# A change to a kernel

A Trainium2 kernel in raw Bass. Each change is traced through the code before it is run; then its result is given, and at the end why.

## The inputs

From the reference program:

~~~python
kernel_name = 'mk_adaln_d2_jaxref_r8_31ac50'
~~~

The reference program's inputs, by name, type and shape:

~~~text
L0_attn_q: float32 [8, 256, 128]
L0_attn_W_query: float32 [16, 128, 8]
L0_attn_W_key: float32 [16, 128, 8]
L0_attn_W_val: float32 [16, 128, 8]
L0_attn_W_out: float32 [16, 8, 128]
L0_ffn_gate_w: float32 [32, 128]
L0_ffn_expert_gate: float32 [32, 64, 128]
L0_ffn_expert_up: float32 [32, 64, 128]
L0_ffn_expert_down: float32 [32, 128, 64]
L0_ffn_shared_gate_w: float32 [64, 128]
L0_ffn_shared_up_w: float32 [64, 128]
L0_ffn_shared_down_w: float32 [128, 64]
L0_c: float32 [8, 128]
L0_wmod: float32 [128, 768]
L1_attn_Wqkv: float32 [128, 384]
L1_attn_bqkv: float32 [384]
L1_attn_Wln: float32 [128, 128]
L1_attn_bln: float32 [128]
L1_ffn_gamma_x: float32 [128]
L1_ffn_gamma_slot: float32 [128]
L1_ffn_slot_embeds: float32 [8, 64, 128]
L1_ffn_w1: float32 [128, 512]
L1_ffn_w2: float32 [512, 128]
L1_c: float32 [8, 128]
L1_wmod: float32 [128, 768]
~~~

## The kernel

This version passes the check below. Parts that the changes do not touch are left out, as marked.

~~~python
from contextlib import ExitStack
import numpy as np
import concourse.bass as bass
from concourse import mybir
F32 = mybir.dt.float32
F32R = mybir.dt.float32r
ALU = mybir.AluOpType
ACT = mybir.ActivationFunctionType
AX = mybir.AxisListType
P = 128
B, S, D = 8, 256, 128
TB = S // P
TILES = B * TB
H, DK = 16, 8
HB = 4
HG = H // HB
STACK = P // HB
M_ROW = 3 * DK
E, I = 32, 64
# ... lines 20 to 22 left out
SB = 2
N2 = SB * S
SLOTS = 512
SC = SLOTS // P
# ... lines 27 to 29 left out
ATTN_SCALE = float(1.0 / np.sqrt(DK))
L0A, L0F, L1A, L1F = range(4)
# ... lines 32 to 38 left out
def norm_vector_stats(nc, dve, s, name, x_tiles, stats, mv, n):
    k = len(x_tiles)
    for t, x in enumerate(x_tiles):
        nc.vector.bn_stats(stats[:, t, :], x).then_inc(s[name + "_stats"], 1)
    nc.vector.drain()
    for t in range(k):
        nc.vector.bn_aggr(mv[:, t, :], stats[:, t, :]).then_inc(s[name + "_mv"], 1)
# ... lines 46 to 51 left out
def norm_vector_apply(nc, dve, s, name, x_tiles, mv, rstd, h0, n):
    dve.wait_ge(s[name + "_rstd"], n + 1)
    for t, x in enumerate(x_tiles):
        nc.vector.tensor_scalar(h0[:, t, :], x, mv[:, t, 0:1], rstd[:, t:t + 1],
                                ALU.subtract, ALU.mult).then_inc(s[name + "_h0"], 1)
NORM_SEMS = ["stats", "mv", "veps", "rstd", "h0"]
def network(nc, A, out, phases=4):
    with ExitStack() as ctx:
        def sb(name, shape, dt=F32):
            return ctx.enter_context(nc.sbuf_tensor(name, shape, dt))
        def sems(prefix, names, own=ctx):
# ... lines 63 to 66 left out
        T = {}
        T["x"] = sb("x", [P, TILES, D])
        T["ident"] = sb("ident", [P, P])
        T["ones"] = sb("ones", [P, P])
        T["ones_r"] = sb("ones_r", [P, P], F32R)
        T["mod"] = sb("mod", [P, 4, 3, B])
        T["neg_half"] = sb("neg_half", [P, 8])
        T["half"] = sb("half", [P, 8])
        T["eps"] = sb("eps", [P, 8])
        T["rows"] = sb("rows", [P, 5])
        T["wq"] = sb("wq", [P, H, DK])
# ... lines 78 to 83 stand in the diff
        T["wqk_lo"] = sb("wqk_lo", [P, 2, HG, P], F32R)
        T["gate_t"] = sb("gate_t", [P, E])
        T["gu_hi"] = sb("gu_hi", [P, 2, EP, P], F32R)
        T["gu_lo"] = sb("gu_lo", [P, 2, EP, P], F32R)
        T["down"] = sb("down", [P, EP, P])
        T["sh_hi"] = sb("sh_hi", [P, 2, I], F32R)
        T["sh_lo"] = sb("sh_lo", [P, 2, I], F32R)
        T["sh_down"] = sb("sh_down", [I, P])
        T["sel"] = sb("sel", [2 * E, EP, P], F32R)
        T["wqkv"] = sb("wqkv", [P, 3 * D])
# ... lines 94 to 117 left out
def prepare(nc, ctx, T, A, sb, sems):
    with ExitStack() as own:
        def tmp(name, shape, dt=F32):
            return own.enter_context(nc.sbuf_tensor("p_" + name, shape, dt))
# ... lines 122 to 130 left out
        ct = tmp("ct", [P, 2, B])
        wmod = tmp("wmod", [P, 2, 6 * D])
        slot = tmp("slot", [P, SC, D])
        slot_sq = tmp("slot_sq", [P, SC, D])
        slot_n = tmp("slot_n", [P, SC, D])
        ss = tmp("ss", [P, SC])
# ... lines 137 to 149 stand in the diff
            @block.sync
            def _(sp):
                sp.dma_start(c[:, 0, :], A["L0_c"]).then_inc(s["small"], 16)
                sp.dma_start(c[:, 1, :], A["L1_c"]).then_inc(s["small"], 16)
                sp.dma_start(wmod[:, 0, :], A["L0_wmod"]).then_inc(s["small"], 16)
                sp.dma_start(wmod[:, 1, :], A["L1_wmod"]).then_inc(s["small"], 16)
# ... lines 156 to 161 left out
            def _(pool):
# ... lines 163 to 170 left out
                nc.gpsimd.memset(sel0[:, :, :, :], 0.0).then_inc(s["sel0"], 1)
                pool.wait_ge(s["sel0"], 1)
                nc.gpsimd.affine_select(out=sel0[:, :, :, :], in_=sel0[:, :, :, :], compare_op=ALU.not_equal, fill=1.0,
                                        base=0, pattern=[[-2, EP], [-1, 2], [0, I]], channel_multiplier=1).then_inc(s["sel0"], 1)
                pool.wait_ge(s["sel0"], 2)
                nc.gpsimd.affine_select(out=sel0[:, :, :, :], in_=sel0[:, :, :, :], compare_op=ALU.not_equal, fill=1.0,
# ... lines 177 to 182 stand in the diff
            def _(act):
                act.dma_start(T["rows"][:, :], A["rows"]).then_inc(s["wqkv"], 16)
                act.dma_start(T["wq"][:, :, :], A["L0_attn_W_query"].rearrange("h d k -> d h k")).then_inc(s["wqkv"], 16)
                act.dma_start(T["wk"][:, :, :], A["L0_attn_W_key"].rearrange("h d k -> d h k")).then_inc(s["wqkv"], 16)
                act.dma_start(T["wv"][:, :, :], A["L0_attn_W_val"].rearrange("h d k -> d h k")).then_inc(s["wqkv"], 16)
                act.dma_start(T["wo"][:, :], A["L0_attn_W_out"].rearrange("h k e -> (h k) e")).then_inc(s["wqkv"], 16)
# ... lines 189 to 202 left out
                for n, (k, r) in enumerate(rounds):
                    act.wait_ge(s["tr"], n + 1)
                    if k < 2:
                        nc.scalar.activation(T["gu_hi"][:, k, 4 * r:4 * r + 4, :], ps[n % 4][:, :], ACT.Copy).then_inc(s["hi"], 1)
                    else:
                        nc.scalar.activation(T["down"][:, 4 * r:4 * r + 4, :], ps[n % 4][:, :], ACT.Copy).then_inc(s["fr"], 1)
                act.wait_ge(s["sh_ps"], 1)
# ... lines 210 to 215 stand in the diff
                dve.wait_ge(s["wqkv"], 5 * 16)
                dve.wait_ge(s["stk0"], 2)
                for w, st in ((T["wq"], T["wqs"]), (T["wk"], T["wks"])):
                    for k in range(3):
                        nc.vector.tensor_copy(st[:, :, :, k, :], w[:, :, :].rearrange("p (g i) k -> p g i k", i=HB)).then_inc(s["stk"], 1)
                dve.wait_ge(s["stk"], 6)
                for j, st in enumerate((T["wqs"], T["wks"])):
                    nc.vector.tensor_copy(T["wqk_hi"][:, j, :, :], st.rearrange("p g i c k -> p g (i c k)")).then_inc(s["stkhi"], 1)
                dve.wait_ge(s["stkhi"], 2)
                for j, st in enumerate((T["wqs"], T["wks"])):
                    nc.vector.tensor_tensor(T["wqk_lo"][:, j, :, :], st.rearrange("p g i c k -> p g (i c k)"),
                                            T["wqk_hi"][:, j, :, :].bitcast(F32), ALU.subtract).then_inc(s["stklo"], 1)
# ... lines 228 to 231 left out
                nc.vector.tensor_copy(T["mod"][:, :, 0, :], mod_ps[:, :, 0, :]).then_inc(s["mod"], 1)
                nc.vector.tensor_scalar(T["mod"][:, :, 1, :], mod_ps[:, :, 1, :], 1.0, None, ALU.add).then_inc(s["mod"], 1)
# ... lines 234 to 240 left out
                nc.vector.scalar_tensor_tensor(T["mod"][:, :, 2, :], sgn[:, :, :], -1.0, mag[:, :, :], ALU.add, ALU.mult).then_inc(s["mod"], 1)
# ... lines 242 to 244 left out
                nc.vector.tensor_copy(T["sel"][:, :, :], sel0[:, :, :, :].rearrange("p a j i -> p a (j i)")).then_inc(s["sel"], 1)
# ... lines 246 to 253 left out
                nc.vector.tensor_tensor(T["sh_lo"][:, :, :].rearrange("p a b -> p (a b)"), ps[6][:, 0:2 * I],
                                        T["sh_hi"][:, :, :].bitcast(F32).rearrange("p a b -> p (a b)"), ALU.subtract).then_inc(s["sh_lo"], 1)
                dve.wait_ge(s["l1"], 14 * 16)
                nc.vector.tensor_tensor(slot_sq[:, :, :], slot[:, :, :], slot[:, :, :], ALU.mult).then_inc(s["ssq"], 1)
                dve.wait_ge(s["ssq"], 1)
                nc.vector.tensor_reduce(ss[:, :], slot_sq[:, :, :], AX.X, ALU.add).then_inc(s["ss"], 1)
                dve.wait_ge(s["sn"], 1)
                nc.vector.tensor_scalar(sn[:, :], sn[:, :], 1e-12, float(D) ** -0.5, ALU.max, ALU.mult).then_inc(s["snm"], 1)
# ... lines 262 to 269 left out
            def _(pe):
# ... lines 271 to 273 left out
                    last = nc.tensor.transpose(ps[4][:, l * B:(l + 1) * B], cs[:, l, :], T["ident"][0:B, 0:B])
# ... lines 275 to 292 left out
                        last = nc.tensor.transpose(ps[n % 4][:, q * P:(q + 1) * P], src, T["ident"][:, :])
                    last.then_inc(s["tr"], 1)
                pe.wait_ge(s["l1"], 14 * 16)
                nc.tensor.transpose(ps[6][:, 0:I], shg[:, :], T["ident"][0:I, 0:I])
                nc.tensor.transpose(ps[6][:, I:2 * I], shu[:, :], T["ident"][0:I, 0:I])
                nc.tensor.transpose(ps[6][0:I, 2 * I:2 * I + P], shd[:, :], T["ident"][:, :])
                nc.tensor.transpose(ps[6][:, 2 * I + P:2 * I + P + E], gw[:, :], T["ident"][0:E, 0:E]).then_inc(s["sh_ps"], 1)
                pe.wait_ge(s["slot_n"], 1)
# ... lines 301 to 306 stand in the diff
            return own.enter_context(nc.sbuf_tensor("a_" + name, shape, dt))
        stats = tmp("stats", [P, TB, 6])
        mv = tmp("mv", [P, TB, 2])
        veps = tmp("veps", [P, 8])
        rstd = tmp("rstd", [P, 8])
        h0 = tmp("h0", [P, TB, D])
        ht = tmp("ht", [P, S])
        ht_hi = tmp("ht_hi", [P, S], F32R)
# ... lines 315 to 333 stand in the diff
        ma = own.enter_context(nc.psum_tensor("a_ma", [P, 512], F32))
# ... lines 335 to 521 stand in the diff
            return own.enter_context(nc.sbuf_tensor("e_" + name, shape, dt))
        h2_hi = tmp("h2_hi", [P, B * S], F32R)
        h2_lo = tmp("h2_lo", [P, B * S], F32R)
        ct_r = tmp("ct_r", [2 * E, B * S], F32R)
        score = tmp("score", [P, TILES, E])
# ... lines 527 to 529 left out
def expert_inputs(nc, T, sems, h2_hi, h2_lo, score):
    with ExitStack() as own:
        def tmp(name, shape, dt=F32):
            return own.enter_context(nc.sbuf_tensor("i_" + name, shape, dt))
        stats = tmp("stats", [P, TB, 6])
        mv = tmp("mv", [P, TB, 2])
        veps = tmp("veps", [P, 8])
        rstd = tmp("rstd", [P, 8])
        h0 = tmp("h0", [P, TB, D])
        ht = tmp("ht", [P, S])
# ... lines 540 to 542 left out
        with nc.Block() as block:
# ... lines 544 to 548 left out
            def _(dve):
                with dve.Fori(0, B) as b:
                    xt = [T["x"][:, bass.ds(TB * b + t, 1), :].rearrange("p a d -> p (a d)") for t in range(TB)]
# ... lines 552 to 558 left out
            def _(act):
                with act.Fori(0, B) as b:
                    act.wait_ge(s["ht_ps"], b + 1)
                    act.wait_ge(s["lo"], b)
                    nc.scalar.activation(ht[:, :], hp[:, 0:S], ACT.Identity, scale=T["mod"][:, L0F, 1, bass.ds(b, 1)],
                                         bias=T["mod"][:, L0F, 0, bass.ds(b, 1)]).then_inc(s["ht"], 1)
# ... lines 565 to 575 left out
                        last = nc.tensor.transpose(hp[:, t * P:(t + 1) * P], h0[:, t, :], T["ident"][:, :])
# ... lines 577 to 583 left out
def routing(nc, T, sems, score, ct_r):
    with ExitStack() as own:
        def tmp(name, shape, dt=F32):
            return own.enter_context(nc.sbuf_tensor("r_" + name, shape, dt))
# ... lines 588 to 600 left out
        ps = [own.enter_context(nc.psum_tensor(f"r_ps{i}", [P, 512], F32)) for i in range(4)]
# ... lines 602 to 661 left out
def expert_products(nc, T, sems, h2_hi, h2_lo, ct_r):
    with ExitStack() as own:
        def tmp(name, shape, dt=F32):
            return own.enter_context(nc.sbuf_tensor("x_" + name, shape, dt))
# ... lines 666 to 669 left out
        yts = tmp("yts", [P, N2])
        diag = tmp("diag", [P, SB, P])
# ... lines 672 to 678 left out
        with nc.Block() as block:
            @block.tensor
            def _(pe):
                with pe.Fori(0, B // SB) as q:
                    f0 = NP * q
                    cols = bass.ds(N2 * q, N2)
                    def project(p):
                        m = P if p < EP else I
                        w_hi = [T["gu_hi"][:, j, p, :] if p < EP else T["sh_hi"][:, j, :] for j in range(2)]
                        w_lo = [T["gu_lo"][:, j, p, :] if p < EP else T["sh_lo"][:, j, :] for j in range(2)]
                        if p < 2:
                            pe.wait_ge(s["act"], f0)
                        for j, dst in enumerate((g_ps[p % 2], u_ps[p % 2])):
                            nc.tensor.matmul(dst[0:m, :], w_hi[j], h2_hi[:, cols], start=True, stop=False)
                            nc.tensor.matmul(dst[0:m, :], w_hi[j], h2_lo[:, cols], start=False, stop=False)
                            nc.tensor.matmul(dst[0:m, :], w_lo[j], h2_hi[:, cols], start=False, stop=True).then_inc(s[("g", "u")[j]], 1)
                        if p < EP:
                            nc.tensor.matmul(w_ps[p % 2][:, :], T["sel"][:, p, :], ct_r[:, cols], start=True, stop=True).then_inc(s["u"], 1)
# ... lines 697 to 737 left out
                        nc.vector.tensor_scalar(diag[:, k, :], T["ident"][:, :], T["mod"][:, L0F, 2, bass.ds(SB * q + k, 1)], None,
                                                ALU.mult).then_inc(s["diag"], 1)
# ... lines 740 to 758 left out
def linear_attention(nc, T, sems):
    with ExitStack() as own:
        def tmp(name, shape, dt=F32):
            return own.enter_context(nc.sbuf_tensor("l_" + name, shape, dt))
        NT = TB * SB
        stats = tmp("stats", [P, NT, 6])
        mv = tmp("mv", [P, NT, 2])
        veps = tmp("veps", [P, 8])
        rstd = tmp("rstd", [P, 8])
        h0 = tmp("h0", [P, NT, D])
        ht = tmp("ht", [P, N2])
# ... lines 770 to 791 left out
        yts = tmp("yts", [P, N2])
        diag = tmp("diag", [P, SB, P])
        ht_ps = own.enter_context(nc.psum_tensor("l_ht_ps", [P, 512], F32))
        qk_ps = own.enter_context(nc.psum_tensor("l_qk", [P, NT, 2 * D], F32))
# ... lines 796 to 810 left out
                    nc.gpsimd.tensor_tensor(nq[:, :], n2[:, :], T["half"][:, 0:NT], ALU.pow).then_inc(s["nq"], 1)
                    pool.wait_ge(s["kn"], q + 1)
                    nc.gpsimd.tensor_tensor(knr[:, :], kn[:, :], T["half"][:, 0:SB], ALU.pow).then_inc(s["knr"], 1)
# ... lines 814 to 820 left out
                        nc.vector.tensor_scalar(diag[:, k, :], T["ident"][:, :], T["mod"][:, L1A, 2, bass.ds(SB * q + k, 1)], None,
                                                ALU.mult).then_inc(s["diag"], 1)
# ... lines 823 to 895 left out
                        last = nc.tensor.transpose(ht_ps[:, t * P:(t + 1) * P], h0[:, t, :], T["ident"][:, :])
# ... lines 897 to 899 left out
                        nc.tensor.matmul(qk_ps[:, t, :], ht[:, t * P:(t + 1) * P], T["wqkv"][:, 0:2 * D], start=True, stop=False)
# ... lines 901 to 903 left out
                        nc.tensor.matmul(v_ps[:, t, :], ht[:, t * P:(t + 1) * P], T["wqkv"][:, 2 * D:3 * D], start=True, stop=False)
# ... lines 905 to 919 left out
                        last = nc.tensor.transpose(qt_ps[:, t * P:(t + 1) * P], q2n[:, t, :], T["ident"][:, :])
# ... lines 921 to 925 left out
                        nc.tensor.matmul(z, T["wqkv"][:, 2 * D:3 * D], ht[:, k * S:(k + 1) * S], start=True, stop=False)
# ... lines 927 to 938 left out
        def tmp(name, shape, dt=F32):
            return own.enter_context(nc.sbuf_tensor("s_" + name, shape, dt))
        stats = tmp("stats", [P, TB, 6])
        mv = tmp("mv", [P, TB, 2])
        veps = tmp("veps", [P, 8])
        rstd = tmp("rstd", [P, 8])
        h0 = tmp("h0", [P, TB, D])
        ht = tmp("ht", [P, S])
# ... lines 947 to 987 left out
                    nc.gpsimd.tensor_tensor(norm[:, :], ssum[:, :], T["half"][:, 0:TB], ALU.pow).then_inc(s["norm"], 1)
            @block.vector
            def _(dve):
                nc.vector.tensor_scalar(gdiag[:, :], T["ident"][:, :], T["gx"][:, 0:1], float(D) ** 0.5,
                                        ALU.mult, ALU.mult).then_inc(s["gdiag"], 1)
# ... lines 993 to 996 left out
                    nc.vector.tensor_scalar(bdiag[:, :], T["ident"][:, :], T["mod"][:, L1F, 2, bass.ds(b, 1)], None,
                                            ALU.mult).then_inc(s["bdiag"], 1)
# ... lines 999 to 1001 left out
                    nc.vector.tensor_scalar(norm[:, :], norm[:, :], 1e-12, None, ALU.max).then_inc(s["nm"], 1)
# ... lines 1003 to 1015 left out
                        nc.vector.tensor_scalar(d_slot[:, k, :], T["ident"][:, :], m_slot[:, k:k + 1], -1.0,
                                                ALU.mult, ALU.mult).then_inc(s["d"], 1)
                    for t in range(TB):
                        nc.vector.tensor_scalar(d_tok[:, t, :], T["ident"][:, :], m_tok[:, t:t + 1], -1.0,
                                                ALU.mult, ALU.mult).then_inc(s["d"], 1)
# ... lines 1021 to 1065 left out
                        last = nc.tensor.transpose(pd[:, t * P:(t + 1) * P], h0[:, t, :], T["ident"][:, :])
# ... lines 1067 to 1150 left out
~~~

## The check

Each version is built for the chip and then run in the instruction-level simulator with its race detector on. The run must end, and the outputs must be finite and agree with the reference within bounds. A version can fail by a data race, a semaphore race, a deadlock, NaN or inf, wrong values, a read of memory that it has not written, or a refusal by the build. The simulator fills memory that was never written with NaN and refuses most reads of bytes that still belong to an earlier tile.

## Change 1, to the kernel above

~~~diff
--- before.py
+++ after.py
@@ -78,6 +78,8 @@
         T["wk"] = sb("wk", [P, H, DK])
         T["wv"] = sb("wv", [P, H, DK])
         T["wo"] = sb("wo", [P, D])
+        T["diag"] = sb("diag", [P, 4, B, P])
+        T["wo_b"] = sb("wo_b", [P, B, D])
         T["wqs"] = sb("wqs", [P, HG, HB, 4, DK])
         T["wks"] = sb("wks", [P, HG, HB, 4, DK])
         T["wqk_hi"] = sb("wqk_hi", [P, 2, HG, P], F32R)
@@ -137,13 +139,14 @@
         sn = tmp("sn", [P, SC])
         sr = tmp("sr", [P, SC])
         sgn = tmp("sgn", [P, 4, B])
+        wot = tmp("wot", [P, P])
         raw = tmp("raw", [P, 4, B])
         mag = tmp("mag", [P, 4, B])
         sel0 = tmp("sel0", [2 * E, EP, 2, I])
         ps = [own.enter_context(nc.psum_tensor(f"p_ps{i}", [P, 512], F32)) for i in range(8)]
         s = sems("p", ["x", "small", "wqkv", "gate", "up", "downw", "l1", "const", "id0", "cs", "ct_ps", "ct",
                        "mod_ps", "mod", "sgn", "raw", "gates", "stk0", "stk", "stkhi", "stklo", "tr", "hi", "lo", "fr",
-                       "ssq", "ss", "sn", "snm", "sr", "slot_n", "sel0", "selm", "sel", "gt", "sh_hi", "sh_lo", "sh_ps"], own)
+                       "ssq", "ss", "sn", "snm", "sr", "slot_n", "sel0", "selm", "sel", "gt", "sh_hi", "sh_lo", "sh_ps", "diag", "wot_ps", "wot", "wob_ps", "wob"], own)
         x = T["x"]
         rounds = [(k, r) for k in range(3) for r in range(EP // 4)]
         with nc.Block() as block:
@@ -177,6 +180,10 @@
                                         base=-E, pattern=[[-2, EP], [-1, 2], [0, I]], channel_multiplier=1).then_inc(s["selm"], 1)
                 nc.gpsimd.memset(T["wqs"][:, :, :, :, :], 0.0).then_inc(s["stk0"], 1)
                 nc.gpsimd.memset(T["wks"][:, :, :, :, :], 0.0).then_inc(s["stk0"], 1)
+                pool.wait_ge(s["mod"], 3)
+                for site in range(4):
+                    nc.gpsimd.tensor_tensor(T["diag"][:, site, :, :], T["ident"][:, :].unsqueeze(1).to_broadcast([P, B, P]),
+                                            T["mod"][:, site, 2, :].unsqueeze(2).to_broadcast([P, B, P]), ALU.mult).then_inc(s["diag"], 1)
                 pool.wait_ge(s["ss"], 1)
                 nc.gpsimd.tensor_tensor(sn[:, :], ss[:, :], T["half"][:, 0:SC], ALU.pow).then_inc(s["sn"], 1)
             @block.scalar
@@ -210,6 +217,11 @@
                 nc.scalar.activation(T["sh_hi"][:, :, :], ps[6][:, 0:2 * I], ACT.Copy).then_inc(s["sh_hi"], 1)
                 nc.scalar.activation(T["sh_down"][:, :], ps[6][0:I, 2 * I:2 * I + P], ACT.Copy).then_inc(s["gt"], 1)
                 nc.scalar.activation(T["gate_t"][:, :], ps[6][:, 2 * I + P:2 * I + P + E], ACT.Copy).then_inc(s["gt"], 1)
+                act.wait_ge(s["wot_ps"], 1)
+                nc.scalar.activation(wot[:, :], ps[0][:, 0:P], ACT.Copy).then_inc(s["wot"], 1)
+                for k in range(2):
+                    act.wait_ge(s["wob_ps"], k + 1)
+                    nc.scalar.activation(T["wo_b"][:, 4 * k:4 * k + 4, :], ps[1 + k][:, :], ACT.Copy).then_inc(s["wob"], 1)
                 act.wait_ge(s["l1"], 14 * 16)
             @block.vector
             def _(dve):
@@ -301,6 +313,17 @@
                 for k in range(SC):
                     last = nc.tensor.transpose(ps[7][:, k * P:(k + 1) * P], slot_n[:, k, :], T["ident"][:, :])
                 last.then_inc(s["sh_ps"], 1)
+                pe.wait_ge(s["wqkv"], 5 * 16)
+                pe.wait_ge(s["fr"], 4)
+                nc.tensor.transpose(ps[0][:, 0:P], T["wo"][:, :], T["ident"][:, :]).then_inc(s["wot_ps"], 1)
+                pe.wait_ge(s["wot"], 1)
+                pe.wait_ge(s["diag"], 1)
+                for k in range(2):
+                    nc.tensor.matmul(ps[1 + k][:, :], wot[:, :], T["diag"][:, L0A, 4 * k:4 * k + 4, :].rearrange("p b n -> p (b n)"),
+                                     start=True, stop=True).then_inc(s["wob_ps"], 1)
+def need(eng, sem, n):
+    if not isinstance(n, int) or n > 0:
+        eng.wait_ge(sem, n)
 def attention(nc, T, sems):
     with ExitStack() as own:
         def tmp(name, shape, dt=F32):
@@ -315,19 +338,17 @@
         ht_lo = tmp("ht_lo", [P, S], F32R)
         hs = tmp("hs", [P, 2, 2, S])
         qs = tmp("qs", [P, HG, S], F32R)
-        ks = tmp("ks", [P, HG, S], F32R)
-        qblk = tmp("qblk", [P, HG, HB, S], F32R)
-        vaug = tmp("vaug", [P, TB, H, STACK])
-        mx = tmp("mx", [P, TB, HB, HG])
-        nm = tmp("nm", [P, TB, HB, HG, 2])
-        mt = tmp("mt", [2 * H, S], F32R)
+        ks = [tmp(f"ks{i}", [P, HG, S], F32R) for i in range(2)]
+        qblk = [tmp(f"qblk{i}", [P, HG, HB, S], F32R) for i in range(2)]
+        vaug = [tmp(f"vaug{i}", [P, TB, H, STACK]) for i in range(2)]
+        mx = tmp("mx", [P, TB, HG, HB])
+        nm = tmp("nm", [P, TB, HG, HB, 2])
+        mt = [tmp(f"mt{i}", [2 * HB, 2, S]) for i in range(2)]
         pt = tmp("pt", [P, 2, TB, HB, S])
         us = tmp("us", [P, HG, S])
         rec = tmp("rec", [P, TB, H])
         o = tmp("o", [P, TB, H, DK])
         ots = tmp("ots", [P, S])
-        yts = tmp("yts", [P, S])
-        diag = tmp("diag", [P, P])
         ring = [own.enter_context(nc.psum_tensor(f"a_ring{i}", [P, 2, S], F32)) for i in range(2)]
         st = [own.enter_context(nc.psum_tensor(f"a_st{i}", [P, 2, S], F32)) for i in range(2)]
         u = own.enter_context(nc.psum_tensor("a_u", [P, HG, S], F32))
@@ -335,187 +356,310 @@
         mb = own.enter_context(nc.psum_tensor("a_mb", [P, 512], F32))
         s = sems("a", ["n_" + n for n in NORM_SEMS] +
                  ["ht_ps", "ht", "ht_hi", "ht_lo", "v_ps", "v", "qk_ps", "qk_hs", "qs", "ks", "ring_free", "qblk",
-                  "s_ps", "mx", "nm_hi", "nm", "mt_ps", "mt", "mblk", "st_ps", "pt", "pv", "us", "ut_ps", "rec", "o",
-                  "ot_ps", "ots", "yt_ps", "yts", "diag", "xo", "x1", "zero", "vinit"], own)
+                  "s_ps", "nm_hi", "nm", "mt_ps", "mt", "mblk0", "mblk1", "st_ps", "pt", "pv", "us", "ut_ps", "rec", "o",
+                  "ot_ps", "ots", "xo", "x1", "zero", "vinit"], own)
         FILLS = 4 + 16
-        STEPS = [(g, qt, ip) for g in range(HG) for qt in range(TB) for ip in range(2)]
+        STEPS = [(g, t, ip) for g in range(HG) for t in range(TB) for ip in range(2)]
+        def windows(eng, window):
+            for b in (0, 1):
+                window(b, b % 2)
+            with eng.Fori(0, (B - 4) // 2) as turn:
+                window(2 * turn + 2, 0, True)
+                window(2 * turn + 3, 1, True)
+            for b in range(B - 2, B + 2):
+                window(b, b % 2)
+        def parts(b, inner):
+            if inner:
+                return True, True, True, True
+            return b < B, 1 <= b <= B, 2 <= b, b + 1 < B
         with nc.Block() as block:
             @block.gpsimd
             def _(pool):
-                nc.gpsimd.memset(qblk[:, :, :, :].bitcast(F32), 0.0).then_inc(s["zero"], 1)
-                nc.gpsimd.memset(vaug[:, :, :, :], 0.0).then_inc(s["vinit"], 1)
-                pool.wait_ge(s["vinit"], 1)
-                nc.gpsimd.memset(vaug[:, :, :, DK:DK + 1], 1.0).then_inc(s["zero"], 1)
+                for i in range(2):
+                    nc.gpsimd.memset(qblk[i][:, :, :, :].bitcast(F32), 0.0).then_inc(s["zero"], 1)
+                    nc.gpsimd.memset(vaug[i][:, :, :, :], 0.0).then_inc(s["vinit"], 1)
+                    pool.wait_ge(s["vinit"], i + 1)
+                    nc.gpsimd.memset(vaug[i][:, :, :, DK:DK + 1], 1.0).then_inc(s["zero"], 1)
                 with pool.Fori(0, B) as b:
                     norm_pool_rstd(nc, pool, s, "n", mv, veps, rstd, T["eps"], T["neg_half"], b)
+                    pool.wait_ge(s["ht_hi"], b + 1)
+                    nc.gpsimd.tensor_tensor(ht_lo[:, :], ht[:, :], ht_hi[:, :].bitcast(F32), ALU.subtract).then_inc(s["ht_lo"], 1)
             @block.sync
             def _(sp):
-                sp.wait_ge(s["zero"], 2)
-                with sp.Fori(0, B) as b:
-                    sp.wait_ge(s["qs"], 2 * b + 2)
+                def maxima(b, half, par):
+                    sp.wait_ge(s["mt"], 2 * b + half + 1)
                     for i in range(HB):
-                        r = slice(i * STACK, (i + 1) * STACK)
-                        sp.dma_start(qblk[r, :, i, :].bitcast(F32), qs[r, :, :].bitcast(F32)).then_inc(s["qblk"], 16)
-                sp.wait_ge(s["mblk"], 16 * HG * HB * B)
+                        r = i * STACK + M_ROW
+                        sp.dma_start(qblk[par][r:r + 2, 2 * half:2 * half + 2, i, :].bitcast(F32),
+                                     mt[half][2 * i:2 * i + 2, :, :]).then_inc(s[f"mblk{half}"], 16)
+                def window(b, par, inner=False):
+                    front, back, tail, nxt = parts(b, inner)
+                    if front:
+                        sp.wait_ge(s["qs"], 2 * b + 2)
+                        for i in range(HB):
+                            r = slice(i * STACK, (i + 1) * STACK)
+                            sp.dma_start(qblk[par][r, :, i, :].bitcast(F32), qs[r, :, :].bitcast(F32)).then_inc(s["qblk"], 16)
+                    if back:
+                        maxima(b - 1, 1, 1 - par)
+                    if front:
+                        maxima(b, 0, par)
+                sp.wait_ge(s["zero"], 4)
+                windows(sp, window)
             @block.vector
             def _(dve):
-                dve.sem_inc(s["ring_free"], 1)
-                with dve.Fori(0, B) as b:
-                    xt = [T["x"][:, bass.ds(TB * b + t, 1), :].rearrange("p a d -> p (a d)") for t in range(TB)]
-                    norm_vector_stats(nc, dve, s, "n", xt, stats, mv, b)
-                    norm_vector_apply(nc, dve, s, "n", xt, mv, rstd, h0, b)
-                    nc.vector.tensor_scalar(diag[:, :], T["ident"][:, :], T["mod"][:, L0A, 2, bass.ds(b, 1)], None,
-                                            ALU.mult).then_inc(s["diag"], 1)
-                    dve.wait_ge(s["ht_hi"], b + 1)
-                    nc.vector.tensor_tensor(ht_lo[:, :], ht[:, :], ht_hi[:, :].bitcast(F32), ALU.subtract).then_inc(s["ht_lo"], 1)
+                def tiles(b):
+                    if isinstance(b, int):
+                        return [T["x"][:, TB * b + t, :] for t in range(TB)]
+                    return [T["x"][:, bass.ds(TB * b + t, 1), :].rearrange("p a d -> p (a d)") for t in range(TB)]
+                def stack(b, k, par):
+                    dve.wait_ge(s["qk_hs"], 4 * b + k + 1)
+                    j, dst, name = (0, qs, "qs") if k < 2 else (1, ks[par], "ks")
+                    g = 2 * (k % 2)
+                    if k == 0:
+                        need(dve, s["qblk"], 16 * HB * b)
+                    nc.vector.scalar_tensor_tensor(dst[:, g:g + 2, :].rearrange("p a n -> p (a n)"),
+                                                   ring[k % 2][:, :, :].rearrange("p a n -> p (a n)"), T["rows"][:, 2 * j:2 * j + 1],
+                                                   hs[:, k % 2, :, :].rearrange("p a n -> p (a n)"), ALU.mult, ALU.add).then_inc(s[name], 1)
+                def output(b, t):
+                    dve.wait_ge(s["ut_ps"], TB * b + t + 1)
+                    ut = mb[:, :].rearrange("p (h k) -> p h k", k=STACK)
+                    nc.vector.reciprocal(rec[:, t, :], ut[:, :, DK]).then_inc(s["rec"], 1)
+                    dve.wait_ge(s["rec"], TB * b + t + 1)
+                    nc.vector.tensor_tensor(o[:, t, :, :], ut[:, :, 0:DK], rec[:, t, :].unsqueeze(2).to_broadcast([P, H, DK]),
+                                            ALU.mult).then_inc(s["o"], 1)
+                def negate(b, half):
+                    dve.wait_ge(s["ring_free"], FILLS * b + 12 + 8 * half)
+                    need(dve, s["mt_ps"], 2 * b + half - 1)
+                    g = slice(2 * half, 2 * half + 2)
+                    m, hi, lo = (a.rearrange("p t g i -> p t (g i)") for a in
+                                 (mx[:, :, g, :], nm[:, :, g, :, 0], nm[:, :, g, :, 1]))
+                    nc.vector.tensor_scalar(hi.bitcast(F32R), m, -1.0, None, ALU.mult).then_inc(s["nm_hi"], 1)
+                    dve.wait_ge(s["nm_hi"], 2 * b + half + 1)
+                    nc.vector.scalar_tensor_tensor(lo.bitcast(F32R), m, -1.0, hi, ALU.mult, ALU.subtract).then_inc(s["nm"], 1)
+                def window(b, par, inner=False):
+                    front, back, tail, nxt = parts(b, inner)
+                    if isinstance(b, int) and b == 0:
+                        norm_vector_stats(nc, dve, s, "n", tiles(0), stats, mv, 0)
+                        norm_vector_apply(nc, dve, s, "n", tiles(0), mv, rstd, h0, 0)
+                    for k in range(4):
+                        if front:
+                            stack(b, k, par)
+                            dve.wait_ge(s[("qs", "qs", "ks", "ks")[k]], 2 * b + k % 2 + 1)
+                            dve.sem_inc(s["ring_free"], 1)
+                        if front and k == 1:
+                            values(b, par)
+                        if tail and k == 3:
+                            output(b - 2, 0)
+                    if nxt:
+                        norm_vector_stats(nc, dve, s, "n", tiles(b + 1), stats, mv, b + 1)
+                    if tail:
+                        output(b - 2, 1)
+                    for k, (g, t, ip) in enumerate(STEPS):
+                        if front:
+                            dve.wait_ge(s["s_ps"], 16 * b + k + 1)
+                            nc.vector.tensor_reduce(mx[:, t, g, 2 * ip:2 * ip + 2], ring[k % 2][:, :, :], AX.X, ALU.max).then_inc(s["ring_free"], 1)
+                            if k == 7:
+                                negate(b, 0)
+                            if k == 15:
+                                negate(b, 1)
+                        if tail and k == 1:
+                            dve.wait_ge(s["xo"], b - 1)
+                            x2 = T["x"][:, TB * (b - 2):TB * (b - 1), :] if isinstance(b, int) else T["x"][:, bass.ds(TB * b - 2 * TB, TB), :]
+                            x2 = x2.rearrange("p a d -> p (a d)")
+                            nc.vector.tensor_tensor(x2, x2, mb[:, 0:S], ALU.add).then_inc(s["x1"], 1)
+                        if nxt and k == 3:
+                            norm_vector_apply(nc, dve, s, "n", tiles(b + 1), mv, rstd, h0, b + 1)
+                def values(b, par):
                     dve.wait_ge(s["v_ps"], b + 1)
-                    for t in range(TB):
-                        nc.vector.tensor_copy(vaug[:, t, :, 0:DK], ma[:, S + t * P:S + (t + 1) * P].rearrange("p (h k) -> p h k", k=DK)).then_inc(s["v"], 1)
-                    for k in range(4):
-                        dve.wait_ge(s["qk_hs"], 4 * b + k + 1)
-                        j, dst, name = (0, qs, "qs") if k < 2 else (1, ks, "ks")
-                        g = 2 * (k % 2)
-                        nc.vector.scalar_tensor_tensor(dst[:, g:g + 2, :].rearrange("p a n -> p (a n)"),
-                                                       ring[k % 2][:, :, :].rearrange("p a n -> p (a n)"), T["rows"][:, 2 * j:2 * j + 1],
-                                                       hs[:, k % 2, :, :].rearrange("p a n -> p (a n)"), ALU.mult, ALU.add).then_inc(s[name], 1)
-                        dve.wait_ge(s[name], 2 * b + k % 2 + 1)
-                        dve.sem_inc(s["ring_free"], 1)
-                    for k, (g, qt, ip) in enumerate(STEPS):
-                        dve.wait_ge(s["s_ps"], 16 * b + k + 1)
-                        nc.vector.tensor_reduce(mx[:, qt, 2 * ip:2 * ip + 2, g], ring[k % 2][:, :, :], AX.X, ALU.max).then_inc(s["ring_free"], 1)
-                    dve.wait_ge(s["ring_free"], FILLS * (b + 1) + 1)
-                    nc.vector.tensor_scalar(nm[:, :, :, :, 0].bitcast(F32R).rearrange("p t i g -> p t (i g)"),
-                                            mx[:, :, :, :].rearrange("p t i g -> p t (i g)"), -1.0, None, ALU.mult).then_inc(s["nm_hi"], 1)
-                    dve.wait_ge(s["nm_hi"], b + 1)
-                    nc.vector.scalar_tensor_tensor(nm[:, :, :, :, 1].bitcast(F32R).rearrange("p t i g -> p t (i g)"),
-                                                   mx[:, :, :, :].rearrange("p t i g -> p t (i g)"), -1.0,
-                                                   nm[:, :, :, :, 0].rearrange("p t i g -> p t (i g)"),
-                                                   ALU.mult, ALU.subtract).then_inc(s["nm"], 1)
-                    for t in range(TB):
-                        dve.wait_ge(s["ut_ps"], TB * b + t + 1)
-                        ut = (ma, mb)[t][:, :].rearrange("p (h k) -> p h k", k=STACK)
-                        nc.vector.reciprocal(rec[:, t, :], ut[:, :, DK]).then_inc(s["rec"], 1)
-                        dve.wait_ge(s["rec"], TB * b + t + 1)
-                        nc.vector.tensor_tensor(o[:, t, :, :], ut[:, :, 0:DK], rec[:, t, :].unsqueeze(2).to_broadcast([P, H, DK]),
-                                                ALU.mult).then_inc(s["o"], 1)
-                    dve.wait_ge(s["xo"], b + 1)
-                    x2 = T["x"][:, bass.ds(TB * b, TB), :].rearrange("p a d -> p (a d)")
-                    nc.vector.tensor_tensor(x2, x2, mb[:, S:2 * S], ALU.add).then_inc(s["x1"], 1)
+                    need(dve, s["pv"], HG * (b - 1))
+                    for t in range(TB):
+                        nc.vector.tensor_copy(vaug[par][:, t, :, 0:DK], ma[:, S + t * P:S + (t + 1) * P].rearrange("p (h k) -> p h k", k=DK)).then_inc(s["v"], 1)
+                windows(dve, window)
             @block.scalar
             def _(act):
-                with act.Fori(0, B) as b:
+                def modulated(b):
+                    at = (lambda c: T["mod"][:, L0A, c, b:b + 1]) if isinstance(b, int) else (lambda c: T["mod"][:, L0A, c, bass.ds(b, 1)])
                     act.wait_ge(s["ht_ps"], b + 1)
-                    nc.scalar.activation(ht[:, :], ma[:, 0:S], ACT.Identity, scale=T["mod"][:, L0A, 1, bass.ds(b, 1)],
-                                         bias=T["mod"][:, L0A, 0, bass.ds(b, 1)]).then_inc(s["ht"], 1)
+                    need(act, s["qk_ps"], 4 * b)
+                    nc.scalar.activation(ht[:, :], ma[:, 0:S], ACT.Identity, scale=at(1), bias=at(0)).then_inc(s["ht"], 1)
                     act.wait_ge(s["ht"], b + 1)
                     nc.scalar.activation(ht_hi[:, :], ht[:, :], ACT.Copy).then_inc(s["ht_hi"], 1)
-                    for k in range(4):
-                        act.wait_ge(s["qk_ps"], 4 * b + k + 1)
-                        j = k // 2
-                        bias = T["rows"][:, 4:5] if j else 0.0
-                        nc.scalar.activation(hs[:, k % 2, :, :].bitcast(F32R), ring[k % 2][:, :, :], ACT.Identity, bias=bias,
-                                             scale=T["rows"][:, 2 * j + 1:2 * j + 2]).then_inc(s["qk_hs"], 1)
-                    act.wait_ge(s["mt_ps"], b + 1)
-                    nc.scalar.activation(mt[:, :], mb[0:2 * H, 0:S], ACT.Copy).then_inc(s["mt"], 1)
-                    act.wait_ge(s["mt"], b + 1)
-                    for i in range(HB):
-                        r = i * STACK + M_ROW
-                        for g in range(HG):
-                            act.dma_start(qblk[r:r + 2, g, i, :].bitcast(F32),
-                                          mt[i * 2 * HG + 2 * g:i * 2 * HG + 2 * g + 2, :].bitcast(F32)).then_inc(s["mblk"], 16)
-                    for k, (g, nt, ip) in enumerate(STEPS):
-                        act.wait_ge(s["st_ps"], 16 * b + k + 1)
-                        if nt == 0 and ip == 0:
-                            if g >= 2:
-                                act.wait_ge(s["pv"], HG * b + g - 1)
-                            else:
-                                act.wait_ge(s["pv"], HG * b)
-                        nc.scalar.activation(pt[:, g % 2, nt, 2 * ip:2 * ip + 2, :], st[k % 2][:, :, :], ACT.Exp,
-                                             scale=ATTN_SCALE).then_inc(s["pt"], 1)
-                    act.wait_ge(s["pv"], HG * (b + 1))
-                    for g in (0, 2):
-                        nc.scalar.activation(us[:, g:g + 2, :], u[:, g:g + 2, :], ACT.Copy).then_inc(s["us"], 1)
-                    act.wait_ge(s["ot_ps"], b + 1)
-                    nc.scalar.activation(ots[:, :], ma[:, 0:S], ACT.Copy).then_inc(s["ots"], 1)
-                    act.wait_ge(s["yt_ps"], b + 1)
-                    nc.scalar.activation(yts[:, :], mb[:, 0:S], ACT.Copy).then_inc(s["yts"], 1)
+                def rounded(b, k):
+                    act.wait_ge(s["qk_ps"], 4 * b + k + 1)
+                    j = k // 2
+                    bias = T["rows"][:, 4:5] if j else 0.0
+                    nc.scalar.activation(hs[:, k % 2, :, :].bitcast(F32R), ring[k % 2][:, :, :], ACT.Identity, bias=bias,
+                                         scale=T["rows"][:, 2 * j + 1:2 * j + 2]).then_inc(s["qk_hs"], 1)
+                def maxima(b, half):
+                    act.wait_ge(s["mt_ps"], 2 * b + half + 1)
+                    need(act, s[f"mblk{half}"], 16 * HB * b)
+                    nc.scalar.activation(mt[half][:, :, :].bitcast(F32R), ma[0:2 * HB, :].rearrange("p (g n) -> p g n", g=2), ACT.Copy).then_inc(s["mt"], 1)
+                def exponentials(b, k):
+                    g, nt, ip = STEPS[k]
+                    act.wait_ge(s["st_ps"], 16 * b + k + 1)
+                    if k % 4 == 0:
+                        need(act, s["pv"], HG * b + g - 1)
+                    nc.scalar.activation(pt[:, g % 2, nt, 2 * ip:2 * ip + 2, :], st[k % 2][:, :, :], ACT.Exp,
+                                         scale=ATTN_SCALE).then_inc(s["pt"], 1)
+                def products(b, half):
+                    act.wait_ge(s["pv"], HG * b + 2 * half + 2)
+                    if half == 0:
+                        need(act, s["ut_ps"], TB * b)
+                    nc.scalar.activation(us[:, 2 * half:2 * half + 2, :], u[:, 2 * half:2 * half + 2, :], ACT.Copy).then_inc(s["us"], 1)
+                def window(b, par, inner=False):
+                    front, back, tail, nxt = parts(b, inner)
+                    if isinstance(b, int) and b == 0:
+                        modulated(0)
+                    if front:
+                        rounded(b, 0)
+                    if tail:
+                        products(b - 2, 1)
+                    for k in range(16):
+                        if front and 1 <= k <= 3:
+                            rounded(b, k)
+                        if back and k == 4:
+                            maxima(b - 1, 1)
+                        if back:
+                            exponentials(b - 1, k)
+                        if tail and k == 7:
+                            act.wait_ge(s["ot_ps"], b - 1)
+                            need(act, s["xo"], b - 2)
+                            nc.scalar.activation(ots[:, :], mb[:, 0:S], ACT.Copy).then_inc(s["ots"], 1)
+                        if front and k == 12:
+                            maxima(b, 0)
+                        if back and k == 13:
+                            products(b - 1, 0)
+                        if nxt and k == 13:
+                            modulated(b + 1)
+                windows(act, window)
             @block.tensor
             def _(pe):
-                pe.wait_ge(s["zero"], 2)
-                with pe.Fori(0, B) as b:
+                def transposed(b):
                     pe.wait_ge(s["n_h0"], TB * (b + 1))
-                    pe.wait_ge(s["x1"], b)
+                    need(pe, s["mt"], 2 * b - 1)
                     for t in range(TB):
                         last = nc.tensor.transpose(ma[:, t * P:(t + 1) * P], h0[:, t, :], T["ident"][:, :])
                     last.then_inc(s["ht_ps"], 1)
+                def values(b):
                     pe.wait_ge(s["ht"], b + 1)
                     for t in range(TB):
                         last = nc.tensor.matmul(ma[:, S + t * P:S + (t + 1) * P], ht[:, t * P:(t + 1) * P],
                                                 T["wv"][:, :, :].rearrange("p h k -> p (h k)"), start=True, stop=True)
                     last.then_inc(s["v_ps"], 1)
-                    pe.wait_ge(s["ht_lo"], b + 1)
-                    for k in range(4):
-                        pe.wait_ge(s["ring_free"], FILLS * b + k)
-                        j = k // 2
-                        for a in range(2):
-                            g = 2 * (k % 2) + a
-                            dst = ring[k % 2][:, a, :]
-                            nc.tensor.matmul(dst, T["wqk_hi"][:, j, g, :], ht_hi[:, :], start=True, stop=False)
-                            nc.tensor.matmul(dst, T["wqk_hi"][:, j, g, :], ht_lo[:, :], start=False, stop=False)
-                            last = nc.tensor.matmul(dst, T["wqk_lo"][:, j, g, :], ht_hi[:, :], start=False, stop=True)
-                        last.then_inc(s["qk_ps"], 1)
-                    pe.wait_ge(s["ks"], 2 * b + 2)
-                    pe.wait_ge(s["qblk"], 16 * HB * (b + 1))
-                    for k, (g, qt, ip) in enumerate(STEPS):
-                        pe.wait_ge(s["ring_free"], FILLS * b + 4 + k)
-                        for a in range(2):
-                            last = nc.tensor.matmul(ring[k % 2][:, a, :], qblk[:, g, 2 * ip + a, qt * P:(qt + 1) * P],
-                                                    ks[:, g, :], start=True, stop=True)
-                        last.then_inc(s["s_ps"], 1)
-                    pe.wait_ge(s["nm"], b + 1)
-                    for t in range(TB):
-                        last = nc.tensor.transpose(mb[0:2 * H, t * P:(t + 1) * P],
-                                                   nm[:, t, :, :, :].rearrange("p i g l -> p (i g l)"), T["ident"][:, :])
+                def project(b, k):
+                    if k == 0:
+                        pe.wait_ge(s["ht_lo"], b + 1)
+                    need(pe, s["ring_free"], FILLS * b + k - 1)
+                    j = k // 2
+                    for a in range(2):
+                        g = 2 * (k % 2) + a
+                        dst = ring[k % 2][:, a, :]
+                        nc.tensor.matmul(dst, T["wqk_hi"][:, j, g, :], ht_hi[:, :], start=True, stop=False)
+                        nc.tensor.matmul(dst, T["wqk_hi"][:, j, g, :], ht_lo[:, :], start=False, stop=False)
+                        last = nc.tensor.matmul(dst, T["wqk_lo"][:, j, g, :], ht_hi[:, :], start=False, stop=True)
+                    last.then_inc(s["qk_ps"], 1)
+                def scores(b, k, par):
+                    g, qt, ip = STEPS[k]
+                    if k == 0:
+                        pe.wait_ge(s["ks"], 2 * b + 2)
+                        pe.wait_ge(s["qblk"], 16 * HB * (b + 1))
+                    pe.wait_ge(s["ring_free"], FILLS * b + 3 + k)
+                    for a in range(2):
+                        last = nc.tensor.matmul(ring[k % 2][:, a, :], qblk[par][:, g, 2 * ip + a, qt * P:(qt + 1) * P],
+                                                ks[par][:, g, :], start=True, stop=True)
+                    last.then_inc(s["s_ps"], 1)
+                def maxima(b, half, nxt):
+                    pe.wait_ge(s["nm"], 2 * b + half + 1)
+                    if half == 0:
+                        need(pe, s["mt"], 2 * b)
+                    elif nxt:
+                        pe.wait_ge(s["v"], TB * (b + 2))
+                    for g in range(2):
+                        for t in range(TB):
+                            last = nc.tensor.transpose(ma[0:2 * HB, g * S + t * P:g * S + (t + 1) * P],
+                                                       nm[:, t, 2 * half + g, :, :].rearrange("p i l -> p (i l)"), T["ident"][:, :])
                     last.then_inc(s["mt_ps"], 1)
-                    pe.wait_ge(s["mblk"], 16 * HB * HG * (b + 1))
-                    pe.wait_ge(s["v"], TB * (b + 1))
-                    pe.wait_ge(s["us"], 2 * b)
-                    def values(g):
-                        pe.wait_ge(s["pt"], 16 * b + 4 * (g + 1))
-                        for nt in range(TB):
-                            for i in range(HB):
-                                last = nc.tensor.matmul(u[i * STACK:(i + 1) * STACK, g, :], vaug[:, nt, HB * g + i, :],
-                                                        pt[:, g % 2, nt, i, :], start=(nt == 0), stop=(nt == TB - 1),
-                                                        skip_group_check=True)
-                        last.then_inc(s["pv"], 1)
-                    for k, (g, nt, ip) in enumerate(STEPS):
-                        if k >= 2:
-                            pe.wait_ge(s["pt"], 16 * b + k - 1)
-                        else:
-                            pe.wait_ge(s["pt"], 16 * b)
-                        nc.tensor.matmul(st[k % 2][:, :, :].rearrange("p a n -> p (a n)"), ks[:, g, nt * P:(nt + 1) * P],
-                                         qblk[:, g, 2 * ip:2 * ip + 2, :].rearrange("p a n -> p (a n)"),
-                                         start=True, stop=True).then_inc(s["st_ps"], 1)
-                        if nt == 0 and ip == 1 and g >= 1:
-                            values(g - 1)
-                    values(HG - 1)
-                    for t in range(TB):
+                def shifted(b, k, par):
+                    g, nt, ip = STEPS[k]
+                    if k % 8 == 0:
+                        pe.wait_ge(s[f"mblk{k // 8}"], 16 * HB * (b + 1))
+                    need(pe, s["pt"], 16 * b + k - 1)
+                    nc.tensor.matmul(st[k % 2][:, :, :].rearrange("p a n -> p (a n)"), ks[par][:, g, nt * P:(nt + 1) * P],
+                                     qblk[par][:, g, 2 * ip:2 * ip + 2, :].rearrange("p a n -> p (a n)"),
+                                     start=True, stop=True).then_inc(s["st_ps"], 1)
+                def products(b, g, par):
+                    pe.wait_ge(s["pt"], 16 * b + 4 * (g + 1))
+                    if g == 0:
+                        need(pe, s["us"], 2 * b)
+                    for nt in range(TB):
+                        for i in range(HB):
+                            last = nc.tensor.matmul(u[i * STACK:(i + 1) * STACK, g, :], vaug[par][:, nt, HB * g + i, :],
+                                                    pt[:, g % 2, nt, i, :], start=(nt == 0), stop=(nt == TB - 1),
+                                                    skip_group_check=True)
+                    last.then_inc(s["pv"], 1)
+                def heads(b, t):
+                    if t == 0:
                         pe.wait_ge(s["us"], 2 * (b + 1))
-                        for g in range(HG):
-                            last = nc.tensor.transpose((ma, mb)[t][:, g * P:(g + 1) * P], us[:, g, t * P:(t + 1) * P], T["ident"][:, :])
-                        last.then_inc(s["ut_ps"], 1)
+                        need(pe, s["x1"], b)
+                    else:
+                        pe.wait_ge(s["o"], TB * b + t)
+                    for g in range(HG):
+                        last = nc.tensor.transpose(mb[:, g * P:(g + 1) * P], us[:, g, t * P:(t + 1) * P], T["ident"][:, :])
+                    last.then_inc(s["ut_ps"], 1)
+                def outputs_transposed(b):
                     pe.wait_ge(s["o"], TB * (b + 1))
                     for t in range(TB):
-                        last = nc.tensor.transpose(ma[:, t * P:(t + 1) * P], o[:, t, :, :].rearrange("p h k -> p (h k)"), T["ident"][:, :])
+                        last = nc.tensor.transpose(mb[:, t * P:(t + 1) * P], o[:, t, :, :].rearrange("p h k -> p (h k)"), T["ident"][:, :])
                     last.then_inc(s["ot_ps"], 1)
+                def project_out(b):
                     pe.wait_ge(s["ots"], b + 1)
-                    nc.tensor.matmul(mb[:, 0:S], T["wo"][:, :], ots[:, :], start=True, stop=True).then_inc(s["yt_ps"], 1)
-                    pe.wait_ge(s["yts"], b + 1)
-                    pe.wait_ge(s["diag"], b + 1)
-                    for t in range(TB):
-                        last = nc.tensor.matmul(mb[:, S + t * P:S + (t + 1) * P], yts[:, t * P:(t + 1) * P], diag[:, :],
-                                                start=True, stop=True)
+                    w = T["wo_b"][:, b, :] if isinstance(b, int) else T["wo_b"][:, bass.ds(b, 1), :].rearrange("p a e -> p (a e)")
+                    for t in range(TB):
+                        last = nc.tensor.matmul(mb[:, t * P:(t + 1) * P], ots[:, t * P:(t + 1) * P], w, start=True, stop=True)
                     last.then_inc(s["xo"], 1)
+                def window(b, par, inner=False):
+                    front, back, tail, nxt = parts(b, inner)
+                    if isinstance(b, int) and b == 0:
+                        transposed(0)
+                        values(0)
+                    if front:
+                        project(b, 0)
+                    if tail:
+                        products(b - 2, HG - 1, par)
+                    for k in range(8):
+                        if front and 1 <= k <= 3:
+                            project(b, k)
+                        if back:
+                            shifted(b - 1, k, 1 - par)
+                        if back and k == 3:
+                            maxima(b - 1, 1, front)
+                        if tail and k == 3:
+                            heads(b - 2, 0)
+                        if back and k == 5:
+                            products(b - 1, 0, 1 - par)
+                        if tail and k == 5:
+                            heads(b - 2, 1)
+                        if tail and k == 7:
+                            outputs_transposed(b - 2)
+                    for k in range(16):
+                        if front:
+                            scores(b, k, par)
+                        if tail and k == 1:
+                            project_out(b - 2)
+                        if back and k % 2 == 1:
+                            shifted(b - 1, 8 + k // 2, 1 - par)
+                        if back and k == 3:
+                            products(b - 1, 1, 1 - par)
+                        if front and k == 9:
+                            maxima(b, 0, nxt)
+                        if back and k == 11:
+                            products(b - 1, 2, 1 - par)
+                        if nxt and k == 11:
+                            transposed(b + 1)
+                        if nxt and k == 13:
+                            values(b + 1)
+                pe.wait_ge(s["zero"], 4)
+                windows(pe, window)
 def experts(nc, T, sems):
     with ExitStack() as own:
         def tmp(name, shape, dt=F32):
~~~

### Trace

1. Hunks in order.
 - `T`: adds `diag` [P,4,B,P] (16384 B per partition) and `wo_b` [P,B,D] (4096 B).
 - `prepare`: adds `wot` and the semaphores `diag`, `wot_ps`, `wot`, `wob_ps`, `wob`. Pool gets four products, ACT three copies, and PE one transpose and two matmuls in `ps[0]`, `ps[1]`, `ps[2]`.
 - `need` is a wait skipped for integers not above 0.
 - Attention buffers: `ks`, `qblk`, `vaug` doubled; `mx`, `nm` reordered to (g, i); `mt` split in halves; `yts`, `diag` dropped.
 - Attention schedule: SP, DVE, ACT and PE are rewritten as windows, where window b does the front of b, the back of b-1 and the tail of b-2. `ht_lo` moves to Pool, and the maxima DMAs move to SP.

2. Space. Attention temporaries: norm and stats 128, `h0`/`ht`/`ht_hi`/`ht_lo` 4096, `hs` 4096, `qs` 4096, `ks` 8192, `qblk` 32768, `vaug` 8192, `mx`+`nm` 384, `mt` 4096, `pt` 16384, `us` 4096, `rec` 128, `o` 1024, `ots` 1024: 88704 B. The printed `T` tensors come to about 96900 B with EP=16. The sum is about 185600 B, against roughly 208 KiB = 212992 B. Some `T` lines are left out, but 27 KB remain. PSUM: `ring` 2, `st` 2, `u` 2, `ma`, `mb`: 8 banks.

3. `prepare`, Pool. Could `pool.wait_ge(s["mod"], 3)` close a cycle? DVE raises `mod` three times before it waits for `sn`, and Pool has already issued `sel0`, `selm` and `stk0`. No printed cycle. `ident` feeds the PE transposes behind `mod`, so it is ordered before Pool's read. The operands are SBUF only, with zero-step broadcasts.

4. `prepare`, PE and ACT. Rounds n=8..11 use `ps[0..3]` and raise `fr` once each. `pe.wait_ge(s["fr"], 4)` therefore frees all four banks. `wo` is loaded at `wqkv` 80. `wot[e,hk]` against `diag[e,b,n]` gives `wo[hk,n]*gate[n,b]`, N=512, one bank. Site 0 (`L0A`) is Pool's first product, so `diag` 1 suffices. ACT waits for `wot_ps` after its `gt` copies. The producers of `slot_n` are left out; the printed part of its chain is DVE and Pool.

5. Ring. Fill f is 20b+k for projections and 20b+4+k for scores, and it needs f-1 frees. `need(pe, s["ring_free"], FILLS * b + k - 1)` and `FILLS * b + 3 + k` both say so, and the old initial `sem_inc` is gone to match. Is a sequencer `sem_inc` able to mix with a pending reduce? At the end of b, `negate(b,1)` waits for 20b+20, so every reduce has landed before the next `sem_inc`. `negate(b,0)` waits for 20b+12 = 4+8. ACT's `hs[k%2]` is overwritten only after `qk_ps` of k, which needed stack k-2 freed.

6. `ma`, the busiest bank, in PE order: `maxima(b-1,0)`, `transposed(b)`, `values(b)`, `maxima(b-1,1)`, `maxima(b,0)`.
 - `transposed(b)` waits `mt` 2b-1.
 - `values(b)` waits `ht` b+1.
 - `maxima(b-1,1)` waits `v` TB(b+1) while front holds.
 - `maxima(b,0)` waits `mt` 2b.
 Window 0 has no `v` wait: `maxima(0,0)` waits `nm` 1, raised by DVE after its `values(0)` copies, and the Trainium skill gives DVE a strict FIFO. Window 8 calls `maxima(7,1,False)` with no `mt` wait: could ACT still be reading `maxima(7,0)`? `shifted(7,0)` precedes it on PE and waits `mblk0` 512, whose DMAs waited `mt` 15. Closed.

7. `mb`. `heads(b,0)` waits `us` 2(b+1) and `x1` b; `heads(b,1)` waits `o` 2b+1; `outputs_transposed` waits `o` 2b+2; `project_out` waits `ots`; DVE's addition waits `xo` b-1 for batch b-2. Each reader finishes before the next writer. ACT's `need(act, s["xo"], b - 2)` protects `ots`.

8. `u`, `us`, `pt`. `products(b,0)` needs `us` 2b, so both banks of b-1 are read. ACT copies g 0,1 (bank 0) while PE writes g 2,3 (bank 1). The `us` order is (b-2, half 1) then (b-1, half 0), which is monotonic. `pt[g%2]` is reused after `pv` HG*b+g-1, meaning groups through g-2 are done; for g=0 that is group 2 of the previous batch.

9. `qblk`, `ks`, `vaug`. SP writes `qblk[par]` at b after `qs` 2b+2, which depends on project(b,1), issued by PE after every `shifted(b-2,...)` in window b-1. PSUM writes and matmul completions are in program order per the Trainium skill's tensor engine page. `ks[par]` has the same chain. `vaug[par]` waits `pv` HG*(b-1), i.e. all of b-2. Maxima rows for g 0,1 are written after score steps 0..7; steps 8..15 read only g 2,3. The full-row copy of `qs` is complete by `qblk` 64(b+1) before any score, so the maxima land later.

10. DMA semaphores. Could increments of two rounds mix? `mblk0` for b+1 needs ACT's `maxima(b+1,0)`, which waits `mblk0` 64(b+1); `mblk1` is alike. `qblk` for b+1 needs new `qs`, and DVE waits `qblk` 64(b+1) first. Each round is fully landed before the next, as the DMA page's warning on shared semaphores demands.

11. Pool's `ht_lo`. ACT rewrites `ht` and `ht_hi` only after `qk_ps` 4b, behind the projections that waited for `ht_lo` b. Pool then writes `ht_lo` after `ht_hi` b+1. The output is fp32r from fp32 inputs in SBUF; the Trainium skill does not say that Pool refuses it. This is a residual risk only.

12. Deadlock, middle window b=4.
 - PE does project(4,0), products(2,3), then shifted(3,0) on `mblk0` 256, issued by SP in window 3.
 - project(4,3) needs `ring_free` 82, from stack 1. Then `maxima(3,1)` needs `v` 10; DVE's values follow stack 1 and need `pv` 12, already issued.
 - shifted(3,8) needs `mblk1` 256, sent after ACT k=4.
 - ACT k=7 needs `ot_ps` 3, issued at PE k=7; `project_out` follows at scores k=1, and DVE waits `xo` after reduce 1.
 - ACT k=12 needs `mt_ps` 9 from PE k=9, whose `nm` follows reduce 7; `transposed(5)` at k=11 needs that `mt` 9.
 - `exponentials(3,13)` needs shifted 13, issued just before at k=11. `modulated(5)` then lets `values(5)` at k=13 run.
 No cycle.

13. Ends. Windows are 0, 1, then Fori 2..5, then 6..9, so parities and the all-true flags match. Window 1: `exponentials(0,0)` has count -1 and is skipped. Window 8 runs back 7 and tail 6; window 9 runs tail 7. SP's last maxima is (7,1) in window 8.

14. Values. `mx[:, t, g, 2ip:2ip+2]` is transposed as (i l) to rows 2i+l, and the DMA takes `mt[half][2i:2i+2]` to rows 32i+24, 32i+25 of groups 2half, 2half+1. Head and group agree. `nm` is rewritten after `mt_ps` 2b+half-1, the same half of b-1. `h0` for b+1 is written after batch b's `qk_hs`, hence after its transposes.

15. Forecast. No fault was met. The riskiest access is the last `maxima(7,1)` write into `ma` without its own `mt` wait, closed by `pe.wait_ge(s[f"mblk{k // 8}"], 16 * HB * (b + 1))` in `shifted`. What remains are left-out lines and Pool's fp32r output. The version is expected to pass.

Verdict before the run: it passes the check (chance of passing: 80 in 100).

### Result

The version passed the check.

## Why change 1 passed

A near version failed with a semaphore race:

~~~text
SemaphoreRace: SP (I-378) increments semaphore 122:a_mblk from 64 to 80 and is not ordered after PE (I-1816)'s wait for it >= 64, which can be met by SP (I-373) (incremented it to 16), SP (I-374) (incremented it to 32), SP (I-375) (incremented it to 48), SP (I-376) (incremented it to 64) and also by SP (I-374) (incremented it to 32), SP (I-375) (incremented it to 48), SP (I-376) (incremented it to 64) and this update: on hardware the wait may pass after either.
~~~

From that version to this one (the hunks that bear on the fault; 6 others are left out):

~~~diff
--- before.py
+++ after.py
@@ -357,5 +357,5 @@
         s = sems("a", ["n_" + n for n in NORM_SEMS] +
                  ["ht_ps", "ht", "ht_hi", "ht_lo", "v_ps", "v", "qk_ps", "qk_hs", "qs", "ks", "ring_free", "qblk",
-                  "s_ps", "nm_hi", "nm", "mt_ps", "mt", "mblk", "st_ps", "pt", "pv", "us", "ut_ps", "rec", "o",
+                  "s_ps", "nm_hi", "nm", "mt_ps", "mt", "mblk0", "mblk1", "st_ps", "pt", "pv", "us", "ut_ps", "rec", "o",
                   "ot_ps", "ots", "xo", "x1", "zero", "vinit"], own)
         FILLS = 4 + 16
@@ -392,9 +392,7 @@
                         r = i * STACK + M_ROW
                         sp.dma_start(qblk[par][r:r + 2, 2 * half:2 * half + 2, i, :].bitcast(F32),
-                                     mt[half][2 * i:2 * i + 2, :, :]).then_inc(s["mblk"], 16)
+                                     mt[half][2 * i:2 * i + 2, :, :]).then_inc(s[f"mblk{half}"], 16)
                 def window(b, par, inner=False):
                     front, back, tail, nxt = parts(b, inner)
-                    if back:
-                        maxima(b - 1, 1, 1 - par)
                     if front:
                         sp.wait_ge(s["qs"], 2 * b + 2)
@@ -492,5 +493,5 @@
                 def maxima(b, half):
                     act.wait_ge(s["mt_ps"], 2 * b + half + 1)
-                    need(act, s["mblk"], 16 * HB * (2 * b + half - 1))
+                    need(act, s[f"mblk{half}"], 16 * HB * b)
                     nc.scalar.activation(mt[half][:, :, :].bitcast(F32R), ma[0:2 * HB, :].rearrange("p (g n) -> p g n", g=2), ACT.Copy).then_inc(s["mt"], 1)
                 def exponentials(b, k):
@@ -582,5 +583,5 @@
                     g, nt, ip = STEPS[k]
                     if k % 8 == 0:
-                        pe.wait_ge(s["mblk"], 16 * HB * (2 * b + k // 8 + 1))
+                        pe.wait_ge(s[f"mblk{k // 8}"], 16 * HB * (b + 1))
                     need(pe, s["pt"], 16 * b + k - 1)
                     nc.tensor.matmul(st[k % 2][:, :, :].rearrange("p a n -> p (a n)"), ks[par][:, g, nt * P:(nt + 1) * P],
@@ -626,6 +627,4 @@
                     if tail:
                         products(b - 2, HG - 1, par)
-                    if back:
-                        maxima(b - 1, 1, front)
                     for k in range(8):
                         if front and 1 <= k <= 3:
@@ -633,4 +632,6 @@
                         if back:
                             shifted(b - 1, k, 1 - par)
+                        if back and k == 3:
+                            maxima(b - 1, 1, front)
                         if tail and k == 3:
                             heads(b - 2, 0)
~~~

The delicate place is the completion count for the maxima rows, four DMAs of 16 per half. Here each half has its own semaphore: SP issues `.then_inc(s[f"mblk{half}"], 16)`, and PE waits `pe.wait_ge(s[f"mblk{k // 8}"], 16 * HB * (b + 1))`.

In the near version both halves raised `mblk`. PE issued `maxima(b - 1, 1, front)` before `shifted(b - 1, 0, ...)`, so half 1 could reach SP before PE's wait for half 0. ACT's guard for batch 0, half 1 was `16 * HB * (2 * b + half - 1)` = 0, which `need` skips. Likely I-373 to I-376 are half 0's DMAs, I-378 the first of half 1, and I-1816 the wait in `shifted(0, 0)`. The message's second set lacks I-373 and includes I-378: a count of 64 with one half-0 DMA outstanding.

Now a semaphore's next round belongs to the next batch. ACT's `need(act, s[f"mblk{half}"], 16 * HB * b)` requires the previous round complete. PE waits on `mblk0` in `shifted(b, 0)` and on `mblk1` in `shifted(b, 8)`, both before it issues the same half's maxima for b+1.

The rule, stated by the message and the DMA page, is that a wait must not be reachable by a later round's increments in place of those it counts.

The trace in hindsight. The forecast was right. Step 10 decided it: it asks whether two rounds can mix and closes that with ACT's wait for `mblk0` 64(b+1). That is enough. The message's other ordering, that the new increments come after PE's own wait, is not needed as well, though PE's program order supplies it.

One figure is slightly low: with EP=16 the printed `T` tensors of step 2 come to 97396 B, not about 96900 B, so the sum is 186100 B and about 26,700 B remain. Its conclusion stands.

The recount agrees: 88704 B for attention, `ring_free` 82, `v` 10, `mt_ps` 9, `mblk0` 512 for batch 7. Step 2 rested on EP=16 and left-out tensors, and step 4 on left-out producers of `slot_n`. The pass settles, for the build and simulator, the space doubt and step 11's doubt about Pool's fp32r output. The chip was not run.

To carry over. When a pipelined rewrite splits one DMA hand-off into halves, check for each wait that every DMA counted in it has landed, or that the wait is ordered, before any later DMA can raise the same semaphore. Check the first trip separately, where a guard count of 0 is skipped.
